# A change to a kernel

A Trainium2 kernel in raw Bass. Each change is traced through the code before it is run; then its result is given, and at the end why.

## The kernel

This version passes the check below. Parts that the changes do not touch are left out, as marked.

~~~python
from collections import namedtuple
from contextlib import ExitStack
import concourse.bass as bass
from concourse import mybir
P = 128
WINDOW = 48
WINDOW_SHARE_BITS = 16
WINDOW_SHARE = -(-(1 << WINDOW_SHARE_BITS) // WINDOW)
TILES = 5
CHUNK = TILES * P
SLOTS = 5
ROW_PAD = SLOTS
# ... lines 13 to 24 left out
Pick = namedtuple("Pick", "slot tile row place")
# ... lines 26 to 30 left out
BATCH_SLOTS = ((0, 1), (2, 3), (4,))
BATCH_OF_SLOT = (0, 0, 1, 1, 2)
Turn = namedtuple("Turn", "half offset")
def number(turn):
    return 2 * turn.half + turn.offset
def odd(turn):
    return turn.offset % 2
def step_on(turn, steps):
    return Turn(turn.half, turn.offset + steps)
def before(turn, even_count, odd_count):
    passed = even_count * ((turn.offset + 1) // 2) + odd_count * (turn.offset // 2)
    return (even_count + odd_count) * turn.half + passed
def spread(ap, count, axis):
    shape = list(ap.shape)
    shape.insert(axis, count)
    return ap.unsqueeze(axis).broadcast_to(shape)
def since(homes, n):
    count = len(homes)
    for back in range(1, count + 1):
        if homes[(n - back) % count] == homes[n]:
            return back
def gnn_kernel(nc, x, src_cols, src_picks, dst_cols, dst_rows, edge16, edge32, w1a, b1a, w1b_t, b1b,
               w2a, b2a, w2b, b2b, eps, out):
    N, D = x.shape
    EDGE_ROWS = edge16.shape[1]
    D_EDGE = EDGE_ROWS // TILES
    PICK_ROW = P - D
    CHUNKS = edge16.shape[0]
    H1 = b1a.shape[0]
    H2 = b2a.shape[0]
    NP = 125
    BLOCKS = N // NP
    ITERS = CHUNKS // SLOTS
    SUMS = H1 + 1
    H2C = H2 + 1
    R_PAD = 64
    PSUM_COLS = 512
    LN_BLOCKS = 20
    LN_STEPS = BLOCKS // LN_BLOCKS
    GROUP = P // D
    GROUPS = BLOCKS // GROUP
    STEP_GROUPS = LN_BLOCKS // GROUP
# ... lines 73 to 79 left out
    SUMMANDS = 2 * D + 2
    OUT_PARTS = 5
    LATE_ENDS = (20, 40, 60, 80, 92, 100)
    PLACES = ITERS * PICK_ROWS
    SUM_COLS = max(N + 2 * WINDOW, P * BLOCKS)
    WIDES = 3
# ... lines 86 to 91 stand in the diff
    assert PITCH * D <= PSUM_COLS and EDGE_ROWS < PICK_ROW and PIECE <= PITCH == BLOCKS - (PIECES - 1) * PIECE
    assert all(block * PIECE_SHARE >> PIECE_SHARE_BITS == block // PIECE for block in range(BLOCKS))
    assert all(end % BATCH == 0 for end in LATE_ENDS) and LATE_ENDS[-1] == BLOCKS and PAIRS * NP <= PSUM_COLS and BATCHES % OUT_PARTS == 0 and BATCH * P <= PSUM_COLS
    projected_rows = nc.dram_tensor("projected_rows", [N, H1], F32, kind="Internal").ap()
    hidden_rows = nc.dram_tensor("hidden_rows", [N, D], F32, kind="Internal").ap()
    base_rows = nc.dram_tensor("base_rows", [ITERS, ROW_PAD], I32, kind="Internal").ap()
# ... lines 98 to 100 left out
    with ExitStack() as ctx:
        def sb(name, shape, dt=F32, scope=None):
            return (scope or ctx).enter_context(nc.sbuf_tensor(name, shape, dt))
        def sem(name):
            return ctx.enter_context(nc.semaphore(name))
# ... lines 106 to 110 left out
        sums = sb("sums", [P, SUM_COLS])
        w_edge = sb("w_edge", [P, TILES, H1])
# ... lines 113 to 115 left out
        w_out = sb("w_out", [P, GROUP, D])
# ... lines 117 to 146 left out
        def slots_of(parity):
            return slice(parity * SLOTS, (parity + 1) * SLOTS)
        def edge_r(k, parity):
            return edges[:, parity * SLOTS + k, :].rearrange("p (t d) -> p t d", d=D)
        def edge_t(k, parity):
            return edges[:, parity * SLOTS + k, 0:P]
        gathered = [sb(f"gathered{k}", [P, TILES, H1]) for k in range(SLOTS)]
        messages = sb("messages", [P, SLOTS * TILES, SUMS])
# ... lines 155 to 161 stand in the diff
        opened = sem("opened")
        ramps_ready = sem("ramps_ready")
        destinations_in = sem("destinations_in")
        mean_weights_in = sem("mean_weights_in")
        late_weights_in = sem("late_weights_in")
# ... lines 167 to 184 left out
        assert SCRATCH <= SUM_COLS
# ... lines 186 to 194 left out
        def move_rows(engine, to, of, done):
            for rows in SPLIT_ROWS:
                engine.dma_start(to(rows), of(rows)).then_inc(done, 16)
        ROWS_MOVED = 16 * len(SPLIT_ROWS)
        def rows_of_batch(picks, b):
            rows = [pick.row for pick in picks if pick.slot in BATCH_SLOTS[b]]
            return slice(min(rows), max(rows) + 1)
# ... lines 202 to 205 left out
        def ln_blocks(step):
            return slice(step * LN_BLOCKS, (step + 1) * LN_BLOCKS)
# ... lines 208 to 212 left out
        def centre(dve, step, s, blocks_of=ln_blocks):
# ... lines 214 to 219 left out
            nc.vector.tensor_tensor(hidden[0:NP, b, :], nodes[0:NP, b, :], spread(mean, D, 2),
                                    ALU.subtract).then_inc(s["centred"], 1)
        def add_squares(dve, squares, step, s, blocks_of=ln_blocks):
# ... lines 223 to 226 left out
        def scale(dve, step, s, blocks_of=ln_blocks):
# ... lines 228 to 232 left out
            nc.vector.scalar_tensor_tensor(out=hidden[0:NP, b, :], in0=hidden[0:NP, b, :], scalar=0.0,
                                           in1=spread(inverse_root, D, 2), op0=ALU.max,
                                           op1=ALU.mult).then_inc(s["normed"], 1)
        def square(act, squares, step, s, blocks_of=ln_blocks):
# ... lines 237 to 240 left out
        def root(act, step, s, blocks_of=ln_blocks):
# ... lines 242 to 245 left out
        def piece_blocks(j):
            return slice(j * PIECE, BLOCKS if j == PIECES - 1 else (j + 1) * PIECE)
# ... lines 248 to 250 left out
        def segments(blocks):
            for j in range(PIECES):
                piece = piece_blocks(j)
                first, last = max(piece.start, blocks.start), min(piece.stop, blocks.stop)
                if first < last:
                    yield j, slice(first - piece.start, last - piece.start), slice(first - blocks.start, last - blocks.start)
# ... lines 257 to 268 left out
        def subtract_high(engine, blocks, high, p):
            for j, of_piece, of_step in segments(blocks):
                whole_blocks = slice(blocks.start + of_step.start, blocks.start + of_step.stop)
# ... lines 272 to 282 left out
        def gathered_rows(k, row):
            flat = gathered[k][:, :, :].rearrange("p t n -> p (t n)")[:, 0:TILES * row]
            return flat.rearrange("p (t n) -> p t n", n=row)
# ... lines 286 to 288 left out
            return range(step * STEP_GROUPS, (step + 1) * STEP_GROUPS)
        def borrowed_steps(flat, s):
            return flat[:, s * LN_BLOCKS * D:(s + 1) * LN_BLOCKS * D].rearrange("p (b f) -> p b f", f=D)
        def prepare(scope):
            squares, masked = [borrowed_steps(sums[:, 0:SCRATCH_EDGES], s) for s in range(2)], borrowed_steps(
                sums[:, 0:SCRATCH_EDGES], 2)
# ... lines 295 to 300 stand in the diff
            sources_in = sem("sources_in")
            diagonals_in = sem("diagonals_in")
            diagonals_clear = sem("diagonals_clear")
            ident_clear = sem("ident_clear")
            ident_ready = sem("ident_ready")
            counted = sem("counted")
# ... lines 307 to 312 left out
            turned_copied = sem("turned_copied")
# ... lines 314 to 318 left out
            rows_out = [sem(f"rows_out{k}") for k in range(ROW_SLOTS)]
            ln_eps_ready = sem("ln_eps_ready")
            division = sem("division")
            codes_ready = sem("codes_ready")
            places_ready = sem("places_ready")
            codes_turned = sem("codes_turned")
# ... lines 325 to 330 stand in the diff
            def by_scalar(g):
                step, n = divmod(g, STEP_GROUPS)
                return n in (1, 3) if step < CODE_STEP else n < STEP_GROUPS - 1
            def moved(g):
                count = sum(by_scalar(h) == by_scalar(g) for h in range(g + 1))
                return (moved_by_scalar if by_scalar(g) else moved_by_vector), count
            def copy_projected(copy, on, g, done):
# ... lines 338 to 340 left out
                copy(projected[0:NP, g % ROW_SLOTS, :, :],
                     bank[2 + g % 2][0:NP, 0:GROUP * H1].rearrange("p (j n) -> p j n", n=H1)).then_inc(done, 1)
            with nc.Block() as block:
                @block.sync
                def _(sp):
                    def load_nodes(step):
                        move_rows(sp, lambda rows: nodes[rows, ln_blocks(step), :],
                                  lambda rows: x_view[rows, ln_blocks(step), :], x_in[step])
# ... lines 349 to 351 left out
                    for j in range(GROUP):
                        sp.dma_start(w_msg[j * D:(j + 1) * D, j, :], w1a[0:D, :]).then_inc(diagonals_in, 16)
# ... lines 354 to 356 left out
                    sp.dma_start(w1b_ext_t[0:H1, 0:H1], w1b_t).then_inc(mean_weights_in, 16)
                    sp.dma_start(w1b_ext_t[0:H1, H1:SUMS], b1b.unsqueeze(1)).then_inc(mean_weights_in, 16)
                    sp.dma_start(w2a_low[0:H1, :], w2a[D:D + H1, :]).then_inc(mean_weights_in, 16)
                    sp.dma_start(sources[:, :, :], src_cols).then_inc(sources_in, 16)
                    for g in range(GROUPS):
                        done, count = moved(g)
                        sp.wait_ge(done, count)
                        move_rows(sp, lambda rows: projected_view[rows, g * GROUP:(g + 1) * GROUP, :],
                                  lambda rows: projected[rows, g % ROW_SLOTS, :, :], rows_out[g % ROW_SLOTS])
                        if g % STEP_GROUPS == 2:
                            k = g // STEP_GROUPS
                            move_rows(sp, lambda rows: by_iter[rows, k, :], lambda rows: dst_rows[rows, k, :], rows_in)
                        if g == TURN_CODES_AFTER + 1:
                            sp.wait_ge(codes_copied, 2)
                            move_rows(sp, lambda rows: owner_rows[rows, :, :], lambda rows: owner_in[rows, :, :],
# ... lines 372 to 375 left out
                def _(act):
                    def copy_turned(g):
                        act.wait_ge(turned, g + 1)
                        if g >= 2:
                            act.wait_ge(self_products, g - 1)
                        nc.scalar.copy(hidden_t[:, g % 2, 0:NP], bank[g % 2][:, 0:NP]).then_inc(turned_copied, 1)
                    def copy_self(g):
                        act.wait_ge(self_products, g + 1)
# ... lines 384 to 394 stand in the diff
                    for step in range(LEAD):
                        square(act, squares[step % 2], step, norm)
                    for step in range(LEAD):
                        root(act, step, norm)
                    for step in range(LN_STEPS):
                        ahead = step + LEAD
                        for n, g in enumerate(groups_of(step)):
# ... lines 402 to 412 left out
                            if g == TURN_CODES_AFTER:
                                act.wait_ge(codes_turned, 2)
                                nc.scalar.copy(owner_in[0:ITERS, 0:FIRST_CODES, :].rearrange("p r e -> p (r e)"),
                                               bank[6][0:ITERS, 0:FIRST_CODES * P]).then_inc(codes_copied, 1)
                                nc.scalar.copy(owner_in[0:ITERS, FIRST_CODES:PICK_ROWS, :].rearrange("p r e -> p (r e)"),
                                               bank[7][0:ITERS, 0:(PICK_ROWS - FIRST_CODES) * P]
# ... lines 419 to 426 left out
                def _(pool):
                    nc.gpsimd.memset(w_msg[:, :, :], 0.0).then_inc(diagonals_clear, 1)
                    nc.gpsimd.memset(w_self[:, :, :], 0.0).then_inc(diagonals_clear, 1)
                    nc.gpsimd.memset(w_out[:, :, :], 0.0).then_inc(diagonals_clear, 1)
                    nc.gpsimd.memset(w_edge[:, :, :], 0.0).then_inc(diagonals_clear, 1)
# ... lines 432 to 444 left out
                    nc.gpsimd.memset(w_mean[H1:SUMS, H2:H2C], 1.0).then_inc(tail_fills, 1)
                    pool.wait_ge(tail_fills, 1)
                    nc.gpsimd.memset(sums[:, SCRATCH:SUM_COLS], 0.0).then_inc(tail_fills, 1)
                    for k in range(SLOTS):
                        nc.gpsimd.memset(message[k][:, :, H1:SUMS], 1.0).then_inc(tail_fills, 1)
# ... lines 450 to 454 left out
                def _(pe):
                    pe.wait_ge(ident_ready, 1)
                    def turn(g):
                        pe.wait_ge(normed, g * GROUP // LN_BLOCKS + 1)
                        if g >= 2:
                            pe.wait_ge(turned_copied, g - 1)
                        nc.tensor.transpose(bank[g % 2][:, 0:NP],
                                            hidden[0:NP, g * GROUP:(g + 1) * GROUP, :].rearrange("p b f -> p (b f)"),
                                            ident[0:NP, 0:NP]).then_inc(turned, 1)
                    turn(0)
                    for g in range(GROUPS):
                        if g + 1 < GROUPS:
# ... lines 467 to 478 stand in the diff
                        nc.tensor.matmul(bank[4 + g % 2][0:NP, 0:GROUP * H2], hidden_t[:, g % 2, 0:NP],
                                         w_self[:, :, :].rearrange("p j n -> p (j n)"), start=True,
                                         stop=True).then_inc(self_products, 1)
                        if g == TURN_CODES_AFTER - 1:
                            pe.wait_ge(codes_ready, 1)
                            for pick in sorted(PICK_TABLE, key=lambda pick: pick.row):
                                first = pick.row < FIRST_CODES
                                to = bank[6] if first else bank[7]
                                column = (pick.row if first else pick.row - FIRST_CODES) * P
                                turn_codes = nc.tensor.transpose(to[0:ITERS, column:column + P],
                                                                 codes[:, :, pick.place], ident[:, :])
                                if pick.row in (FIRST_CODES - 1, PICK_ROWS - 1):
                                    turn_codes.then_inc(codes_turned, 1)
                @block.vector
                def _(dve):
# ... lines 494 to 524 left out
                        dve.wait_ge(division, 10)
                        nc.vector.scalar_tensor_tensor(out=whole.bitcast(F32), in0=rest, scalar=float(PIECES),
                                                       in1=picked_source, op0=ALU.mult, op1=ALU.add
                                                       ).then_inc(codes_ready, 1)
                    def place():
                        nc.vector.scalar_tensor_tensor(out=places[:, :, :].rearrange("p i r -> p (i r)"),
# ... lines 531 to 536 stand in the diff
                    nc.vector.tensor_copy(window_f[:, :], window_i[:, :])
                    nc.vector.tensor_scalar(minus_piece[:, :], piece_i[:, :], -1.0, None, ALU.mult)
                    for step in range(LEAD):
                        dve.wait_ge(x_in[step], ROWS_MOVED)
                        centre(dve, step, norm)
                    for step in range(LEAD):
                        add_squares(dve, squares[step % 2], step, norm)
                        scale(dve, step, norm)
                    for step in range(LN_STEPS):
                        ahead = step + LEAD
                        for n, g in enumerate(groups_of(step)):
# ... lines 548 to 564 left out
                            if step == CODE_STEP + 1 and n == 2:
                                place()
# ... lines 567 to 572 left out
        def sum_near_windows(layer, scope):
            width, row, table = (SUMS, H1, projected_rows) if layer == 0 else (2 * D, D, hidden_rows)
# ... lines 575 to 577 left out
            added = sem(f"added{layer}")
            indexed = sem(f"indexed{layer}")
            laid_out = sem(f"laid_out{layer}")
            rectified = sem(f"rectified{layer}")
# ... lines 582 to 606 left out
            if layer:
# ... lines 608 to 614 left out
                message_parts = sb("message_parts", [P, SLOTS, TILES, SUMMANDS], F32R, scope=scope)
                onehot_r = sb("onehot_r", [P, SLOTS, TILES, WINDOW], F32R, scope=scope)
            owner_hot = sb(f"owner_hot{layer}", [P, PIECES * PICKS[1] * P], F32R, scope=scope)
# ... lines 618 to 630 left out
            def owners_of(turn):
                return owner_homes[odd(turn) if layer else 0]
            def wait_for_owners(act, turn):
                if layer == 0:
                    act.wait_ge(owners_in[0][0], 16 * number(turn) + 16)
                else:
                    act.wait_ge(owners_in[1][odd(turn)], 16 * (turn.half + turn.offset // 2) + 16)
            placed_halves = placed_flat.rearrange("p (s f b) -> p s f b", s=2, f=D)
            placed_rows = [placed_halves[:, half, :, :] for half in range(2)]
            def batch_hot(b, parity):
                first = PIECES * P * sum(pick.slot < BATCH_SLOTS[b][0] for pick in picks[1])
                rows = rows_of_batch(picks[parity], b)
                return owner_hot[0:NP, first:first + PIECES * P * (rows.stop - rows.start)]
            def pick_hot(pick, j, parity):
                b = BATCH_OF_SLOT[pick.slot]
                hots = batch_hot(b, parity).rearrange("p (j s e) -> p j s e", j=PIECES, e=P)
                return hots[:, j, pick.row - rows_of_batch(picks[parity], b).start, :]
            if layer == 0:
                LOOK, SELECT = 3, 3
                edge_home = [k % 3 for k in range(SLOTS)]
                pick_home = [5 + n % 2 for n in range(ROUND)]
                wide_home = [0, 1, 2, 0, 1] * 2
            else:
# ... lines 654 to 659 stand in the diff
            def window_home(k, turn):
                return window_banks[(odd(turn) + k) % 2]
            placed_home = [n % 2 for n in range(ROUND)]
            ramp = {home: bank[home][:, PSUM_COLS - WINDOW:PSUM_COLS] for home in window_banks}
            GEN_STEP = (0, 1, 3) if layer == 0 else (0, 2, 4)
            piece_order = [PIECES - 1, *range(PIECES - 1)]
            products_of_a_pick = [(j, part) for j in piece_order for part in (part_high, part_low)]
            def picks_of(k, turn):
                return [n for n, pick in enumerate(picks[odd(turn)]) if pick.slot == k]
            def tiles_in(k, parity):
                return TILES - sum(pick.slot == k for pick in picks[parity])
            def picks_before(turn):
                return before(turn, *PICKS)
            def place_in_round(n, turn):
                return n + (PICKS[0] if odd(turn) else 0)
            def out_blocks(part):
                return slice(part * BLOCKS // OUT_PARTS, (part + 1) * BLOCKS // OUT_PARTS)
            def picks_ahead(k, turn):
                if layer == 0:
                    return sum(pick.slot < k - 1 for pick in picks[odd(turn)]) - (k == 0)
                return sum(pick.slot < k for pick in picks[odd(turn)])
# ... lines 681 to 684 left out
            with nc.Block(no_gpsimd_drain=True) as block:
                @block.sync
                def _(sp):
                    def exchange_bounds():
# ... lines 689 to 695 left out
                        sp.dma_start(bases[:, :], base_rows.rearrange("i s -> (i s)").unsqueeze(0)
                                     ).then_inc(bounds_in, 16)
                        sp.dma_start(fars[:, :], far_rows.rearrange("i s -> (i s)").unsqueeze(0)
                                     ).then_inc(bounds_in, 16)
                    if layer == 0:
                        sp.dma_start(edges[0:EDGE_ROWS, slots_of(0), 0:P],
# ... lines 702 to 711 left out
                    if layer == 0:
# ... lines 713 to 716 left out
                        for j in range(2):
                            sp.dma_start(w_out[j * R_PAD:j * R_PAD + H2, j, :], w2b).then_inc(late_weights_in, 16)
                            sp.dma_start(w_out[j * R_PAD + H2:j * R_PAD + H2C, j, :],
                                         b2b.unsqueeze(0)).then_inc(late_weights_in, 16)
# ... lines 721 to 724 left out
                    else:
                        def load_second_next(turn):
                            i = number(turn)
                            sp.wait_ge(squares_up, NBATCHES * i + NBATCHES)
                            load_owners(i + 2, owners_of(turn), owners_in[1][odd(turn)])
                        with sp.Fori(0, HALVES - 1) as half:
                            load_second_next(Turn(half, 0))
                            load_second_next(Turn(half, 1))
                        load_second_next(Turn(0, ITERS - 3))
                    if layer:
                        for part in range(OUT_PARTS):
                            sp.wait_ge(joined, (part + 1) * BATCHES // OUT_PARTS)
                            move_rows(sp, lambda rows: out_view[rows, out_blocks(part), :],
                                      lambda rows: nodes[rows, out_blocks(part), :], stored)
                        sp.wait_ge(stored, ROWS_MOVED * OUT_PARTS)
                @block.gpsimd
                def _(pool):
                    def gathers(k, turn, first=False):
                        i = number(turn)
                        pool.wait_ge(rectified, SLOTS * i + (k + 1))
# ... lines 745 to 748 left out
                        for t in range(tiles_in(k, odd(turn))):
                            if t == tiles_in(k, odd(turn)) // 2 and not first:
                                pool.wait_ge(halves_summed, picks_before(turn) + (picks_ahead(k, turn) + 1))
                                pool.sem_inc(opened, 1)
                            pool.indirect_dma_start(
                                gathered_rows(k, row)[:, t, :], None, table,
                                bass.IndirectOffsetOnAxis(ap=index(k, odd(turn))[:, t:t + 1], axis=0)
# ... lines 756 to 758 left out
                    with pool.Fori(0, HALVES) as half:
                        for offset in (1, 2):
                            for k in range(SLOTS):
                                gathers(k, Turn(half, offset))
                @block.tensor
                def _(pe):
                    def sum_pieces(n, turn):
                        pick, home = picks[odd(turn)][n], place_in_round(n, turn)
                        pe.wait_ge(owners_hot[BATCH_OF_SLOT[pick.slot]], number(turn) + 1)
                        pe.wait_ge(pieces_placed, picks_before(turn) + (n + ROUND + 1 - since(pick_home, home)))
                        for m, (j, part) in enumerate(products_of_a_pick):
                            rows = piece_of(part, j)
                            last = nc.tensor.matmul(
                                bank[pick_home[home]][:, 0:PITCH * D].rearrange(
                                    "p (f b) -> p f b", b=PITCH)[:, :, 0:rows.shape[2]],
                                pick_hot(pick, j, odd(turn)), rows,
# ... lines 775 to 777 left out
                        last.then_inc(pieces_summed, 1)
                    def turn_pick(n, turn):
                        pe.wait_ge(picked, picks_before(turn) + (n + ROUND + 1))
                        pe.wait_ge(picks_copied, picks_before(turn) + (n + ROUND))
                        nc.tensor.transpose(bank[7][:, 0:P], wide_rows[wide_home[place_in_round(n, turn)]][:, :],
                                            ident[:, :]).then_inc(picks_turned, 1)
# ... lines 784 to 793 stand in the diff
                        pe.wait_ge(rectified, SLOTS * i + (k + SLOTS + 1))
                        pe.wait_ge(hot, SLOTS * i + (k + 1))
                        pe.wait_ge(summed, SLOTS * i + (k + SLOTS + 1 - len(window_banks)))
                        for t in range(TILES):
                            last = nc.tensor.matmul(bank[window_home(k, turn)][0:summands, 0:WINDOW],
                                                    summand(k, t), onehot[k][:, t, :],
# ... lines 800 to 820 left out
                    if layer == 0:
# ... lines 822 to 824 left out
                        nc.tensor.matmul(bank[window_banks[1]][0:SUMS, 0:H2], w1b_ext_t[0:H1, :], w2a_low[0:H1, :],
# ... lines 826 to 836 left out
                    with pe.Fori(0, HALVES - 1) as half:
                        chunks(Turn(half, 1))
                        chunks(Turn(half, 2))
# ... lines 840 to 842 left out
                    if layer:
                        pe.wait_ge(summed, SLOTS * ITERS + SLOTS)
                        for q in range(BATCHES):
                            if q >= len(bank):
                                pe.wait_ge(joined, q - len(bank) + 1)
                            for j in range(BATCH):
                                last = nc.tensor.transpose(bank[q % len(bank)][0:NP, j * P:(j + 1) * P],
# ... lines 850 to 852 left out
                def _(act):
                    def make_hots(b, turn):
# ... lines 855 to 858 left out
                        whole_batch = batch_hot(b, odd(turn))
                        hots = whole_batch.rearrange("p (j e) -> p j e", j=PIECES)
                        rows = owners_of(turn)[0:NP, rows_of_batch(picks[odd(turn)], b), :].rearrange("p r e -> p (r e)")
                        for j in range(PIECES):
                            last = nc.scalar.activation(hots[:, j, :], rows, ACT.Square,
# ... lines 864 to 866 left out
                        nc.scalar.activation(whole_batch, whole_batch.bitcast(F32), ACT.Relu, bias=1.0,
                                             scale=-1.0).then_inc(owners_hot[b], 1)
                    def copy_pick(n, turn):
                        act.wait_ge(picks_turned, picks_before(turn) + (n + ROUND + 1))
                        slot = picks[odd(turn)][n].slot
                        act.wait_ge(multiplied, SLOTS * number(turn) + (slot + 1))
                        nc.scalar.copy(edge_t(slot, odd(turn))[PICK_ROW:P, :], bank[7][PICK_ROW:P, 0:P]
                                       ).then_inc(picks_copied, 1)
                    def rectify(k, turn):
                        i = number(turn)
                        act.wait_ge(windows, SLOTS * i + (k + 1))
                        if layer:
                            act.wait_ge(rows_split, SLOTS * i + (k + 1))
                            nc.scalar.activation(message_parts[:, k, :, 0:2 * D], message[k][:, :, 0:2 * D],
                                                 ACT.Relu).then_inc(rectified, 1)
                        else:
                            act.wait_ge(added, SLOTS * i + (k + SLOTS + 1))
# ... lines 884 to 890 stand in the diff
                        i, slots = number(turn), slots_of(odd(turn))
                        if layer == 0:
                            act.dma_start(edges[0:EDGE_ROWS, slots, 0:P],
                                          edge16[bass.ds(SLOTS * i, SLOTS), :, :].rearrange("k d e -> d k e")
                                          ).then_inc(edge_in, 16)
# ... lines 896 to 912 left out
                    act.sem_inc(rectified, SLOTS)
# ... lines 914 to 929 left out
                    with act.Fori(0, HALVES) as half:
                        chunks(Turn(half, 0))
                        chunks(Turn(half, 1))
                    chunks(LAST, last=True)
                @block.vector
                def _(dve):
# ... lines 936 to 956 left out
                    def find_offsets():
                        dve.wait_ge(bounds_in, 48)
                        dve.wait_ge(destinations_in, 16)
                        nc.vector.tensor_tensor(offsets, destinations[:, :, :],
                                                spread(base_all[:, :], TILES, 2), ALU.subtract).then_inc(offset_ready, 1)
                        dve.wait_ge(offset_ready, 1)
                    def finish_preparation():
# ... lines 964 to 966 left out
                        nc.vector.tensor_tensor(self_part[0:NP, :, :], self_part[0:NP, :, :],
                                                spread(bias_self[0:NP, :], BLOCKS, 1), ALU.add)
                        dve.wait_ge(farthest, 1)
                        nc.vector.tensor_copy(far_flag[:, :], far_max[:, :])
                    def select(n, turn):
                        pick, place = picks[odd(turn)][n], place_in_round(n, turn)
                        placed = placed_rows[placed_home[place]]
                        done = picks_before(turn)
                        dve.wait_ge(pieces_summed, done + (n + ROUND + 1))
                        dve.wait_ge(picked, done + (n + ROUND + 1 - since(placed_home, place)))
                        dve.wait_ge(laid_out, 2 * number(turn) + 2)
                        nc.vector.scalar_tensor_tensor(
                            out=placed[:, :, :], in0=spread(window_f[:, 0:PITCH], D, 1),
                            scalar=places_now[:, odd(turn), pick.place:pick.place + 1],
                            in1=bank[pick_home[place]][:, 0:PITCH * D].rearrange("p (f b) -> p f b", f=D),
                            op0=ALU.is_equal, op1=ALU.mult).then_inc(pieces_placed, 1)
                        dve.wait_ge(pieces_placed, done + (n + ROUND + 1))
                        if layer == 0:
                            dve.wait_ge(picks_turned, done + (n + ROUND + 1 - since(wide_home, place)))
                            rows = wide_rows[wide_home[place]][:, PICK_ROW:P]
                        else:
                            dve.wait_ge(rectified, SLOTS * number(turn) + (pick.slot + 1))
                            rows = gathered_rows(pick.slot, row)[:, pick.tile, :]
                        nc.vector.tensor_reduce(rows, placed[:, :, :], AX.X, ALU.add).then_inc(picked, 1)
                    def mark(k, turn):
# ... lines 992 to 994 left out
                        nc.vector.tensor_tensor(
                            onehot[k][:, :, :], spread(ramp[window_home(k, turn)], TILES, 1),
                            spread(offsets_now[:, odd(turn), k, :], WINDOW, 2), ALU.is_equal).then_inc(hot, 1)
                    def add_edges(k, turn):
                        i, counts = number(turn), [16 * tiles_in(k, parity) for parity in range(2)]
# ... lines 1000 to 1013 stand in the diff
                        rows = gathered_rows(k, row)
                        high, low_rest = message[k][:, :, 0:D], message[k][:, :, D:2 * D]
                        dve.wait_ge(added, SLOTS * i + (k + SLOTS + 1))
                        nc.vector.tensor_scalar(high.bitcast(I32), rows.bitcast(I32), HIGH_BITS, HIGH_BITS,
                                                ALU.arith_shift_right, ALU.logical_shift_left
                                                ).then_inc(rows_masked, 1)
                        dve.wait_ge(rows_masked, SLOTS * i + (k + 1))
                        nc.vector.tensor_tensor(low_rest, rows, high, ALU.subtract).then_inc(rows_split, 1)
# ... lines 1022 to 1024 left out
                    def add_window(k, turn, base):
# ... lines 1026 to 1028 left out
                        nc.vector.tensor_tensor(sums[0:width, bass.ds(base, WINDOW)],
                                                sums[0:width, bass.ds(base, WINDOW)],
                                                bank[window_home(k, turn)][0:width, 0:WINDOW],
                                                ALU.add).then_inc(summed, 1)
                    def lay_out(turn):
                        i, parity = number(turn), odd(turn)
# ... lines 1035 to 1039 left out
                    def next_indices(turn):
                        nc.vector.tensor_copy(indices[:, odd(turn), :, :],
# ... lines 1042 to 1060 left out
                    for home in ramp:
                        nc.vector.tensor_copy(ramp[home], window_f[:, :]).then_inc(ramps_ready, 1)
                    dve.sem_inc(added, SLOTS)
# ... lines 1064 to 1074 left out
                    if layer == 0:
                        dve.wait_ge(w_mean_made, 1)
                        nc.vector.tensor_copy(w_mean[0:SUMS, 0:H2], bank[window_banks[1]][0:SUMS, 0:H2]
# ... lines 1078 to 1088 left out
                    with dve.Fori(0, HALVES - 1) as half:
                        chunks(Turn(half, 1))
                        chunks(Turn(half, 2))
# ... lines 1092 to 1096 left out
                    def join(q, half, done):
                        b = slice(q * BATCH, (q + 1) * BATCH)
                        turned_rows = bank[q % len(bank)][0:NP, 0:BATCH * P].rearrange("p (b n) -> p b n", n=P)
                        nc.vector.tensor_tensor(nodes[0:NP, b, :], nodes[0:NP, b, :],
                                                turned_rows[:, :, half * D:(half + 1) * D], ALU.add).then_inc(done, 1)
# ... lines 1102 to 1109 left out
        def sum_far_windows(layer):
            width, row, table = (SUMS, H1, projected_rows) if layer == 0 else (D, D, hidden_rows)
# ... lines 1112 to 1116 left out
            added, moved, hot, window = far_added, far_moved, far_hot, far_window
# ... lines 1118 to 1121 left out
            def chunk_messages(i, k):
                chunk = SLOTS * i + k
                with nc.Block() as block:
                    @block.sync
                    def _(sp):
                        sp.dma_start(index(0, 0), src_cols[:, bass.ds(chunk, 1), :].rearrange("p o t -> p (o t)")
                                     ).then_inc(staged, 16)
                        if layer == 0:
                            sp.dma_start(edge_t(0, 0)[0:EDGE_ROWS, :], edge16[bass.ds(chunk, 1), :, :].rearrange(
# ... lines 1131 to 1135 left out
                    def _(pool):
                        pool.wait_ge(staged, 16)
                        for t in range(TILES):
                            pool.indirect_dma_start(
                                gathered_rows(0, row)[:, t, :], None, table,
                                bass.IndirectOffsetOnAxis(ap=index(0, 0)[:, t:t + 1], axis=0)
                            ).then_inc(gather_in[k], 16)
                    @block.tensor
# ... lines 1144 to 1151 stand in the diff
                        act.wait_ge(added, 1)
                        nc.scalar.activation(message[0][:, :, 0:row], gathered_rows(0, row), ACT.Relu)
                    @block.vector
                    def _(dve):
                        nc.vector.tensor_copy(far_offset[:, :], offsets[:, bass.ds(chunk, 1), :].rearrange(
                            "p o t -> p (o t)"))
                        dve.wait_ge(gather_in[k], 16 * TILES * i + (gathers_done[k] + 16 * TILES))
                        if layer == 0:
                            dve.wait_ge(multiplied, 1)
                            other = bank[0][:, 0:TILES * H1].rearrange("p (t n) -> p t n", n=H1)
                        else:
                            dve.wait_ge(edge_in, 16)
                            other = edge_r(0, 0)
                        nc.vector.tensor_tensor(gathered_rows(0, row), gathered_rows(0, row), other,
                                                ALU.add).then_inc(added, 1)
                clear(staged, edge_in, multiplied, added)
            def add_window(base, w):
                with nc.Block() as block:
                    @block.vector
                    def _(dve):
# ... lines 1172 to 1174 left out
                        nc.vector.tensor_tensor(far_onehot, spread(window_f[:, :], TILES, 1),
                                                spread(far_offset[:, :], WINDOW, 2), ALU.is_equal).then_inc(hot, 1)
                        dve.wait_ge(window, 1)
                        first = nc.s_assert_within(base + w * WINDOW, 0, N - 1 + WINDOW)
                        nc.vector.tensor_tensor(sums[0:width, bass.ds(first, WINDOW)],
                                                sums[0:width, bass.ds(first, WINDOW)],
                                                bank[3][0:width, 0:WINDOW], ALU.add)
                    @block.tensor
                    def _(pe):
                        pe.wait_ge(hot, 1)
                        for t in range(TILES):
                            last = nc.tensor.matmul(bank[3][0:width, 0:WINDOW], message[0][:, t, 0:width],
# ... lines 1187 to 1206 left out
        def update_nodes(scope):
            inverse = sb("inverse", [P, 2, BATCH], scope=scope)
            update = sb("update", [P, AHEAD, BATCH, R_PAD], scope=scope)
            update_t = sb("update_t", [P, 2, PAIRS, P], scope=scope)
# ... lines 1211 to 1222 left out
            turned_copied = sem("turned_copied1")
# ... lines 1224 to 1235 left out
            def late_blocks(step):
                return slice(LATE_ENDS[step - 1] if step else 0, LATE_ENDS[step])
            TURN, OUTPUT = AHEAD, AHEAD + 2
            def blocks(q):
                return slice(q * BATCH, (q + 1) * BATCH)
            with nc.Block(no_gpsimd_drain=True) as block:
                @block.tensor
                def _(pe):
                    def mean(q):
                        if q >= AHEAD:
                            pe.wait_ge(scaled, q - AHEAD + 1)
                        for j in range(BATCH):
                            last = nc.tensor.matmul(bank[q % AHEAD][0:NP, j * P:(j + 1) * P],
# ... lines 1249 to 1251 left out
                    def turn(q):
# ... lines 1253 to 1255 left out
                        if q >= 2:
                            pe.wait_ge(turned_copied, q - 1)
                        for j in range(PAIRS):
                            last = nc.tensor.transpose(
                                bank[TURN + q % 2][:, j * NP:(j + 1) * NP],
# ... lines 1261 to 1266 left out
                    for q in range(BATCHES):
                        if q + 1 < BATCHES:
                            turn(q + 1)
                        pe.wait_ge(turned_copied, q + 1)
                        if q >= 2:
                            pe.wait_ge(advanced, q - 1)
                        for j in range(PAIRS):
                            last = nc.tensor.matmul(bank[OUTPUT + q % 2][0:NP, j * P:(j + 1) * P],
# ... lines 1275 to 1281 left out
                def _(act):
                    def rectify(q):
                        act.wait_ge(shifted, q + 1)
                        nc.scalar.activation(update[0:NP, q % AHEAD, :, 0:H2], update[0:NP, q % AHEAD, :, 0:H2],
                                             ACT.Relu).then_inc(updates, 1)
                    def clear_sums(q):
                        act.wait_ge(means, q + 1)
                        nc.scalar.copy(sums[0:2 * D, 0:N].rearrange("f (p b) -> f p b", b=BLOCKS)[:, :, blocks(q)],
                                       spread(zero_col[0:2 * D, 0:1].broadcast_to([2 * D, NP]), BATCH, 2))
# ... lines 1291 to 1296 left out
                    for q in range(BATCHES):
# ... lines 1298 to 1302 left out
                        nc.scalar.copy(update_t[:, q % 2, :, 0:NP],
                                       bank[TURN + q % 2][:, 0:PAIRS * NP].rearrange("p (j n) -> p j n", n=NP)
                                       ).then_inc(turned_copied, 1)
# ... lines 1306 to 1317 left out
                def _(dve):
                    def first_layer(q):
                        s = q % AHEAD
                        dve.wait_ge(means, q + 1)
                        view = bank[s][0:NP, 0:BATCH * P].rearrange("p (b n) -> p b n", n=P)
# ... lines 1323 to 1329 left out
                        nc.vector.tensor_tensor(update[0:NP, s, :, 0:H2], view[:, :, 0:H2],
                                                spread(inverse[0:NP, 1, :], H2, 2), ALU.mult).then_inc(scaled, 1)
# ... lines 1332 to 1346 left out
                    for q in range(BATCHES):
# ... lines 1348 to 1351 left out
                        nc.vector.tensor_tensor(by_pair, by_pair,
                                                bank[OUTPUT + q % 2][0:NP, 0:PAIRS * P].rearrange(
# ... lines 1354 to 1371 left out
                def _(sp):
                    load_owners(0, owner_in, owners_in[1][0])
                    for step in range(LATE_STEPS):
                        sp.wait_ge(normed, step + 1)
                        move_rows(sp, lambda rows: hidden_view[rows, late_blocks(step), :],
                                  lambda rows: hidden[rows, late_blocks(step), :], hidden_out)
# ... lines 1378 to 1386 left out
        with ExitStack() as own:
            self_part = sb("self_part", [P, BLOCKS, H2], scope=own)
            with ExitStack() as scope:
                prepare(scope)
            with ExitStack() as scope:
                sum_near_windows(0, scope)
                sum_far_windows(0)
            with ExitStack() as scope:
                update_nodes(scope)
        with ExitStack() as scope:
            sum_far_windows(1)
            sum_near_windows(1, scope)
def kernel(**inputs):
# ... lines 1400 to 1405 left out
    arrays = {
# ... lines 1407 to 1413 left out
        "w1a": a["L0_gnn_w1a"], "b1a": a["L0_gnn_b1a"], "w1b_t": a["L0_gnn_w1b"].T, "b1b": a["L0_gnn_b1b"],
# ... lines 1415 to 1425 left out
~~~

## The check

Each version is built for the chip and then run in the instruction-level simulator with its race detector on. The run must end, and the outputs must be finite and agree with the reference within bounds. A version can fail by a data race, a semaphore race, a deadlock, NaN or inf, wrong values, a read of memory that it has not written, or a refusal by the build. The simulator fills memory that was never written with NaN and refuses most reads of bytes that still belong to an earlier tile. The race detector takes semaphore waits and drains, with what follows from them, as order. Queue order serves between TensorE's matmuls and transposes, except in the row-tile case below; on another engine it does not order a compute instruction's write after an earlier compute instruction's read, whatever the distance. It also counts as data races, when nothing orders them, two engines on one PSUM bank and 32-partition quadrant, reads included; two matmuls from different row tiles of one tiling mode into one bank and quadrant; and two Pool instructions in which different Q7 cores both read or both write the same 16 partitions, the cores being counted from each operand's start partition. A wait on an engine's compute instruction covers its earlier compute instructions. Most reads of SBUF or PSUM bytes last written under another tensor's name are refused, padding included.

## Change 1, to the kernel above

~~~diff
--- before.py
+++ after.py
@@ -86,6 +86,7 @@
     SPLIT_ROWS = (slice(0, 112), slice(112, NP))
     assert ITERS == NP and 2 * D <= SUMS
     assert NP * BLOCKS == N and ITERS * SLOTS == CHUNKS and LN_BLOCKS * LN_STEPS == BLOCKS
+    assert TILES // 2 * D_EDGE == 32 and TILES % 2
     assert GROUP * GROUPS == BLOCKS and BATCH * BATCHES == BLOCKS and LN_BLOCKS % BATCH == 0
     assert (WINDOW - 1) * WINDOW_SHARE < 1 << WINDOW_SHARE_BITS and ITERS < P and H2C <= R_PAD and BATCH * H2C <= PSUM_COLS
     assert PIECES >= 3 and STEP_GROUPS == SLOTS and LN_STEPS >= 3 and PITCH <= WINDOW
@@ -155,7 +156,8 @@
         message = [messages[:, k * TILES:(k + 1) * TILES, :] for k in range(SLOTS)]
         owner_in = sb("owner_in", [P, PICK_ROWS, P])
         wide_rows = [sb(f"wide_rows{s}", [P, P]) for s in range(WIDES)]
-        bank = [ctx.enter_context(nc.psum_tensor(f"bank{k}", [P, PSUM_COLS], F32)) for k in range(8)]
+        banks = ctx.enter_context(nc.psum_tensor("banks", [P, 8 * PSUM_COLS], F32))
+        bank = [banks[:, k * PSUM_COLS:(k + 1) * PSUM_COLS] for k in range(8)]
         gathers_in = [[sem(f"gather_in{layer}_{k}") for k in range(SLOTS)] for layer in range(2)]
         bounds_in = sem("bounds_in")
         rows_in = sem("rows_in")
@@ -295,6 +297,8 @@
             w_msg = sb("w_msg", [P, GROUP, H1], scope=scope)
             w_self = sb("w_self", [P, GROUP, H2], scope=scope)
             projected = sb("projected", [P, ROW_SLOTS, GROUP, H1], scope=scope)
+            bias_row = sb("bias_row", [1, GROUP, H1], scope=scope)
+            one_row = sb("one_row", [1, NP], scope=scope)
             hidden_t = sb("hidden_t", [P, 2, P], scope=scope)
             x_in = [sem(f"x_in{step}") for step in range(LN_STEPS)]
             edge_weights_in = sem("edge_weights_in")
@@ -325,6 +329,8 @@
             codes_copied = sem("codes_copied")
             N_DIAGONALS = 2 * GROUP
             N_EDGE_WEIGHTS = TILES + 2
+            bias_in = sem("bias_in")
+            ones_ready = sem("ones_ready")
             LEAD = 2
             CODE_STEP = LN_STEPS - 2
             TURN_CODES_AFTER = GROUPS - 3
@@ -384,11 +390,12 @@
                         nc.scalar.copy(self_part[0:NP, g * GROUP:(g + 1) * GROUP, :],
                                        bank[4 + g % 2][0:NP, 0:GROUP * H2].rearrange("p (j n) -> p j n", n=H2)
                                        ).then_inc(self_copied, 1)
+                    act.dma_start(bias_row[:, :, :], spread(b1a.unsqueeze(0), GROUP, 1)).then_inc(bias_in, 16)
                     act.wait_ge(diagonals_clear, 4)
                     for t in range(TILES):
                         act.dma_start(w_edge[t * D_EDGE:(t + 1) * D_EDGE, t, :], w1a[D:D + D_EDGE, :]
                                       ).then_inc(edge_weights_in, 16)
-                    act.dma_start(w_edge[EDGE_ROWS:EDGE_ROWS + 1, :, :], spread(b1a.unsqueeze(0), TILES, 1)
+                    act.dma_start(w_edge[EDGE_ROWS:EDGE_ROWS + 1, TILES - 1, :], b1a.unsqueeze(0)
                                   ).then_inc(edge_weights_in, 16)
                     act.dma_start(w_edge[PICK_ROW:P, TILES - 1, :], w1a[0:D, :]).then_inc(edge_weights_in, 16)
                     act.wait_ge(ln_eps_ready, 1)
@@ -467,12 +474,16 @@
                             turn(g + 1)
                         if g == 0:
                             pe.wait_ge(diagonals_in, 16 * N_DIAGONALS)
-                        pe.wait_ge(turned_copied, g + 1)
+                            pe.wait_ge(bias_in, 16)
+                            pe.wait_ge(ones_ready, 1)
                         if g >= 2:
                             done, count = moved(g - 2)
                             pe.wait_ge(done, count)
+                        nc.tensor.matmul(bank[2 + g % 2][0:NP, 0:GROUP * H1], one_row[:, :],
+                                         bias_row[:, :, :].rearrange("p j n -> p (j n)"), start=True, stop=False)
+                        pe.wait_ge(turned_copied, g + 1)
                         nc.tensor.matmul(bank[2 + g % 2][0:NP, 0:GROUP * H1], hidden_t[:, g % 2, 0:NP],
-                                         w_msg[:, :, :].rearrange("p j n -> p (j n)"), start=True,
+                                         w_msg[:, :, :].rearrange("p j n -> p (j n)"), start=False,
                                          stop=True).then_inc(products, 1)
                         if g >= 2:
                             pe.wait_ge(self_copied, g - 1)
@@ -531,6 +542,7 @@
                                                        in0=picked_source, scalar=float(-PIECE), in1=block_of,
                                                        op0=ALU.mult, op1=ALU.add).then_inc(places_ready, 1)
                     nc.vector.memset(ln_eps[:, :], LN_EPS).then_inc(ln_eps_ready, 1)
+                    nc.vector.memset(one_row[:, :], 1.0).then_inc(ones_ready, 1)
                     nc.vector.memset(zero_col[:, :], 0.0)
                     nc.vector.memset(edges[64:PICK_ROW, :, 0:P], 1.0)
                     dve.wait_ge(counted, 2)
@@ -654,6 +666,20 @@
                 LOOK, SELECT = 2, 1
                 pick_home = [0, 1, 2, 5, 6, 7, 0, 1, 2, 5, 6, 7, 2, 5]
             window_banks = (3, 4)
+            FRONT = TILES // 2
+            FRONT_ROWS = FRONT * D_EDGE
+            FRONT_HOMES = (((0, 0), (1, 1)), ((1, 0), (2, 1)), ((0, 1), (2, 0)))
+            def front_start(k, half):
+                home, place = FRONT_HOMES[edge_home[k]][half]
+                return home * PSUM_COLS + place * FRONT * H1
+            def front_product(k, half):
+                start = front_start(k, half)
+                return banks[:, start:start + FRONT * H1]
+            def both_fronts(k):
+                start, step = front_start(k, 0), front_start(k, 1) - front_start(k, 0)
+                return banks[:, start:start + 2 * step].rearrange("p (s c) -> p s c", s=2)[:, :, 0:FRONT * H1]
+            def last_product(k):
+                return bank[edge_home[k]][:, 2 * FRONT * H1:TILES * H1]
             summands = width if layer == 0 else SUMMANDS
             def summand(k, t):
                 return message[k][:, t, 0:width] if layer == 0 else message_parts[:, k, t, :]
@@ -784,10 +810,14 @@
                     def edge_products(k, turn):
                         i = number(turn)
                         pe.wait_ge(edge_in, 16 * i + 16)
+                        pe.wait_ge(rectified, SLOTS * i + (k + SLOTS + 1 - since(edge_home, k)))
+                        for half in range(2):
+                            rows = slice(half * FRONT_ROWS, (half + 1) * FRONT_ROWS)
+                            nc.tensor.matmul(front_product(k, half), edge_t(k, odd(turn))[rows, :],
+                                             w_edge[rows, half * FRONT:(half + 1) * FRONT, :].rearrange(
+                                                 "p t n -> p (t n)"), start=True, stop=True)
                         pe.wait_ge(picks_copied, picks_before(turn) + (picks_of(k, turn)[0] + ROUND + 1))
-                        pe.wait_ge(rectified, SLOTS * i + (k + SLOTS + 1 - since(edge_home, k)))
-                        nc.tensor.matmul(bank[edge_home[k]][:, 0:TILES * H1], edge_t(k, odd(turn)),
-                                         w_edge[:, :, :].rearrange("p t n -> p (t n)"),
+                        nc.tensor.matmul(last_product(k), edge_t(k, odd(turn)), w_edge[:, TILES - 1, :],
                                          start=True, stop=True).then_inc(multiplied, 1)
                     def scatter(k, turn):
                         i = number(turn)
@@ -884,7 +914,7 @@
                             tiles = tiles_in(k, odd(turn))
                             act.wait_ge(multiplied, SLOTS * i + (k + SLOTS + 1))
                             nc.scalar.activation(message[k][:, TILES - 1, 0:row],
-                                                 bank[edge_home[k]][:, (TILES - 1) * H1:TILES * H1], ACT.Relu)
+                                                 last_product(k), ACT.Relu)
                             nc.scalar.activation(message[k][:, 0:tiles, 0:row], gathered_rows(k, row)[:, 0:tiles, :],
                                                  ACT.Relu).then_inc(rectified, 1)
                     def load_edges(turn):
@@ -1000,14 +1030,13 @@
                         dve.wait_ge(gather_in[k], before(turn, *counts) + counts[odd(turn)])
                         if layer == 0:
                             dve.wait_ge(multiplied, SLOTS * i + (k + SLOTS + 1))
-                            tiles = tiles_in(k, odd(turn))
-                            other = bank[edge_home[k]][:, 0:tiles * H1].rearrange("p (t n) -> p t n", n=H1)
+                            other = both_fronts(k)
+                            rows = gathered_rows(k, row)[:, 0:2 * FRONT, :].rearrange("p (s t) n -> p s (t n)", s=2)
                         else:
                             dve.wait_ge(edge_in, 16 * i + 16)
                             dve.wait_ge(picked, picks_before(turn) + (picks_of(k, turn)[-1] + ROUND + 1))
-                            tiles = TILES
                             other = edge_r(k, odd(turn))
-                        rows = gathered_rows(k, row)[:, 0:tiles, :]
+                            rows = gathered_rows(k, row)
                         nc.vector.tensor_tensor(rows, rows, other, ALU.add).then_inc(added, 1)
                     def split_rows(k, turn):
                         i = number(turn)
@@ -1144,8 +1173,8 @@
                     def _(pe):
                         if layer == 0:
                             pe.wait_ge(edge_in, 16)
-                            nc.tensor.matmul(bank[0][:, 0:TILES * H1], edge_t(0, 0)[0:EDGE_ROWS + 1, :],
-                                             w_edge[0:EDGE_ROWS + 1, :, :].rearrange("p t n -> p (t n)"),
+                            nc.tensor.matmul(bank[0][:, 0:TILES * H1], edge_t(0, 0)[0:EDGE_ROWS, :],
+                                             w_edge[0:EDGE_ROWS, :, :].rearrange("p t n -> p (t n)"),
                                              start=True, stop=True).then_inc(multiplied, 1)
                     @block.scalar
                     def _(act):
~~~

### Trace

1. Hunks in order.
 - An assert fixes `TILES // 2 * D_EDGE == 32`.
 - Eight `bank{k}` tensors become slices of one tensor `banks`.
 - `bias_row`, `one_row`, `bias_in` and `ones_ready` are new.
 - ACT loads `bias_row`, and `w_edge[EDGE_ROWS]` now gets b1a in the last tile only.
 - PE adds a K=1 bias matmul ahead of the projection, which becomes `start=False`. The wait on `moved(g-2)` now precedes `turned_copied`.
 - DVE fills `one_row`.
 - `FRONT_HOMES`, `front_product`, `both_fronts` and `last_product` are new.
 - `edge_products` becomes two 32-row matmuls plus one 128-row matmul. The `rectified` wait moves up and the `picks_copied` wait moves down.
 - ACT's `rectify` reads `last_product`, and DVE's `add_edges` reads `both_fronts`.
 - The far-window product drops the bias row.

2. Numbers. TILES = 5 gives FRONT = 2 and D_EDGE = 16, so EDGE_ROWS = 80 and FRONT_ROWS = 32. H1 is not printed; `2 * D <= SUMS` and five tiles in one bank bound it. With H1 = 64 as illustration, each bank holds place 0 at columns 0:128, place 1 at 128:256 and the last product at 256:320. `banks` takes 8 × 512 × 4 = 16 KiB per partition, exactly PSUM, as the eight tensors did.

3. Is the bias counted once? Gathered tiles 0 to 3 receive it through `projected_rows`, since every projection starts from one_row × bias_row. Tile 4 receives it from `w_edge` row 80, against the ones that `memset(edges[64:PICK_ROW, :, 0:P], 1.0)` leaves there. The far path gathers biased rows and uses only rows 0:80. Each message has one bias.

4. Are the bias operands written before use? PE waits `bias_in` 16 and `ones_ready` 1 at g = 0, before the first K=1 matmul. The DMA is ACT's first printed instruction, and the memset stands beside `ln_eps`. For g = 2 the bank is bank 2, last read by the copy of g = 0, and `moved(0)` is awaited before the bias matmul overwrites it. `start=True` followed by `start=False` on the same columns is the accumulation sequence that the Trainium skill's PSUM page gives.

5. Are the views right? Home 0 starts at 0 and 640, home 1 at 512 and 1152, home 2 at 128 and 1024. Steps are 640, 640 and 896, and the slices end at 1280, 1792 and 1920, inside 4096. `rows` becomes [P, 2, 128], matching `other`. Half 0 carries tiles 0 and 1, half 1 tiles 2 and 3, with w_edge rows 0:32 and 32:64 respectively. Tile 4's product uses all 128 rows, and w_edge is cleared outside its blocks by the Pool memset. Values agree.

6. Do the two halves collide with each other? They are row tiles 0 and 32. Home 0 uses banks 0 and 1, home 1 banks 1 and 2, home 2 banks 0 and 2. The halves of one slot never share a bank.

7. Do neighbouring slots overwrite each other's columns? Each (bank, place) pair occurs once in `FRONT_HOMES`. Bytes are distinct between homes, and reuse of one home is guarded by `since(edge_home, k)`.

8. Is a bank still private to one slot, as before? With edge_home = [0, 1, 2, 0, 1], slot 0 lies in banks 0 and 1, and slot 1 writes bank 1 place 0 and bank 2 place 1. DVE's `add_edges(0)` reads `both_fronts(0)`, including bank 1 columns 128:256. So slot 1's first matmul and slot 0's add touch bank 1, all four quadrants, on two engines.

9. What orders them? `edge_products(1)` waits `edge_in` 16i+16, and `rectified` at 5i + 1 + 6 − since. For k = 1, going back: slot 0 has home 0, slot 4 home 1, so since = 2 and the value is 5i+5. The count begins with `act.sem_inc(rectified, SLOTS)`, so 5i+5 means every slot of turn i−1. Slot 0 of turn i would bring 5i+6, so its add is not covered. For i = 0 the seed alone satisfies the wait.

10. Other slots. k = 2: since = 5, value 5i+3; home 2 writes bank 2 while slot 1's add may read bank 2 place 1. k = 3: since = 3, value 5i+6, which is slot 0; home 0 writes bank 0 while slot 2 may still read bank 0 place 1. k = 4: value 5i+7, slot 1; it writes bank 1 while slot 3 may read bank 1. At the turn's edge, slot 0 waits 5(i+1)+4, slot 3, yet writes bank 1, which slot 4's add reads. Every neighbouring pair shares a bank.

11. Could another wait close this? `picks_copied` now follows the two front matmuls, so it cannot guard them. `add_edges(0)` itself waits on `multiplied` of slot 0 and on gathers, so it runs after PE has finished slot 0 and is free for slot 1. `scatter(0)` would wait `rectified` 5i+6 and so cover the add, if issued before `edge_products(1)`. The calling order on PE is left out. Three rotating homes with reuse distances of 2 to 5 and `LOOK, SELECT = 3, 3` imply products running ahead of the scatter. A lead of one slot already leaves the add unordered. Waits of `turn_pick` or `sum_pieces` from the hidden schedule might intervene; the printed ones follow select, pick copies and `owners_hot`, not `added`.

12. A second effect in bank 1: slot 0's half 1 is row tile 32, and slot 1's half 0 is row tile 0, in one bank. Between them stands the 128-row `last_product`. Its treatment as order is uncertain, so this is a weaker candidate of the same class.

13. Remaining places. ACT reads `last_product(k)` from the home's bank, and that bank also receives neighbouring fronts: bank 1 for slot 1 receives slot 3's half 1 after a wait for slot 0 only. This repeats the fault with ACT as the reader. The edge rows 0:64 read early do not meet copy_pick's rows PICK_ROW:P. No cycle arises from the moved waits: slot k's fronts need only earlier rectifications.

14. Weighing. Arithmetic, shapes and preparation hold. The reuse wait was made for one bank per slot, while each bank now serves two homes' fronts. The Trainium skill's PSUM page says different addresses in one bank and quadrant still collide. The forecast is a data race by PSUM bank conflict between PE and DVE in layer 0, with the hidden issue order as the remaining doubt.

Verdict before the run: it fails with a data race (chance of passing: 21 in 100).

### Result

The version failed with a data race.

~~~text
PsumBankConflict: PSUM bank conflict (core 0): PE WRITE(banks) and the earlier PE WRITE(banks) both use PSUM bank 1, partitions 0-31, and nothing orders them: the earlier instruction is PE instruction #154 and engine PE is only synchronized with PE instructions through #151. PSUM collision: two Tensor Engine matmuls from different row tiles (stationary operands at SBUF partitions 32 and 0, tiling mode 32x128) write the same PSUM bank quadrant (partitions 0-127 and 0-127) without ordering. The PE array runs different row tiles of one tiling mode concurrently; on trn2 this is NRT error 1004 (PSUM_COLLISION) at 4 or more fp32 columns per matmul and silently wrong sums at 1-2 columns.
Prior Instruction I-1257 :  PE Matmult out=[dt.float32@banks_set+704:[[4096, 128], [1, 192]]] in=[dt.float32@w_edge_set+15552:[[480, 32], [1, 192]], dt.float32@edges_set+51200:[[1600, 32], [1, 128]]] start_tensor_calc=True stop_tensor_calc=True tile_size=(32, 128) tile_position=(32, 0) 
Current Instruction I-1279 :  PE Matmult wait:S[rectified0]>=5 out=[dt.float32@banks_set+512:[[4096, 128], [1, 192]]] in=[dt.float32@w_edge_set:[[480, 32], [1, 192]], dt.float32@edges_set+160:[[1600, 32], [1, 128]]] start_tensor_calc=True stop_tensor_calc=True tile_size=(32, 128) tile_position=(0, 0) 
~~~

## Trying a fix

Step 12 holds: I-1257 (slot 0, row tile 32, column 704) and I-1279 (slot 1, row tile 0, column 512) meet in bank 1; `rectified0>=5` is the seed. Steps 8 to 10 hold too. One bank per slot and one 64-row front matmul remove both clashes.

~~~diff
--- before.py
+++ after.py
@@ -668,15 +668,9 @@
             window_banks = (3, 4)
             FRONT = TILES // 2
-            FRONT_ROWS = FRONT * D_EDGE
-            FRONT_HOMES = (((0, 0), (1, 1)), ((1, 0), (2, 1)), ((0, 1), (2, 0)))
-            def front_start(k, half):
-                home, place = FRONT_HOMES[edge_home[k]][half]
-                return home * PSUM_COLS + place * FRONT * H1
-            def front_product(k, half):
-                start = front_start(k, half)
-                return banks[:, start:start + FRONT * H1]
+            FRONT_ROWS = 2 * FRONT * D_EDGE
+            def front_product(k):
+                return bank[edge_home[k]][:, 0:2 * FRONT * H1]
             def both_fronts(k):
-                start, step = front_start(k, 0), front_start(k, 1) - front_start(k, 0)
-                return banks[:, start:start + 2 * step].rearrange("p (s c) -> p s c", s=2)[:, :, 0:FRONT * H1]
+                return front_product(k).rearrange("p (s c) -> p s c", s=2)
             def last_product(k):
                 return bank[edge_home[k]][:, 2 * FRONT * H1:TILES * H1]
@@ -812,9 +806,7 @@
                         pe.wait_ge(edge_in, 16 * i + 16)
                         pe.wait_ge(rectified, SLOTS * i + (k + SLOTS + 1 - since(edge_home, k)))
-                        for half in range(2):
-                            rows = slice(half * FRONT_ROWS, (half + 1) * FRONT_ROWS)
-                            nc.tensor.matmul(front_product(k, half), edge_t(k, odd(turn))[rows, :],
-                                             w_edge[rows, half * FRONT:(half + 1) * FRONT, :].rearrange(
-                                                 "p t n -> p (t n)"), start=True, stop=True)
+                        nc.tensor.matmul(front_product(k), edge_t(k, odd(turn))[0:FRONT_ROWS, :],
+                                         w_edge[0:FRONT_ROWS, 0:2 * FRONT, :].rearrange("p t n -> p (t n)"),
+                                         start=True, stop=True)
                         pe.wait_ge(picks_copied, picks_before(turn) + (picks_of(k, turn)[0] + ROUND + 1))
                         nc.tensor.matmul(last_product(k), edge_t(k, odd(turn)), w_edge[:, TILES - 1, :],
~~~

Each front now starts at row tile 0, and fronts and last product share one bank private to the slot, so the `since(edge_home, k)` wait again covers DVE and ACT reads. The zeros of `w_edge` keep the 64-row product exact. No wait is added, so no new cycle. The 64-row front and the 128-row product share a bank, but not a tiling mode. A fault in the hidden schedule is the remaining risk. Chance of passing: 87 in 100.

The patched version passed the check.

The run confirms that the patched version passes; it was not run on a chip. It does not show that the PE and DVE clash of steps 8 to 10 would have occurred. "Steps 8 to 10 hold too" is too wide: step 8's "columns 128:256" are 192:384 with H1 = 96, which follows from the 192 columns that the message gives for a front of two tiles. The patch cures the fault and adds no wait. It gives up the two 32-row tiles and any overlap between them.

## Why change 1 failed

The rule that decides is in the check's text and the Trainium skill's PSUM page: different row tiles of one tiling mode must not write one bank and quadrant unordered, and separate columns do not help. Before the change the edge product of each slot was one 128-row matmul, so these products had no two row tiles that could meet.

Harm on a chip from this pair is unclear: the message gives error 1004 at 4 or more fp32 columns per matmul, but a 128-row matmul stands between these two.

The trace in hindsight. The forecast of a data race was right, but its leading cause was not the reported one. Step 14's "between PE and DVE" is false as a forecast of the message: the pair is PE with PE, which step 12 ranks "a weaker candidate".

Step 5's "Steps are 640, 640 and 896" rests on step 2's illustration of H1 = 64; with 96 they are 704, 704 and 832, the ends are 1408, 1920 and 1856, and the rows are [P, 2, 192]. They still fit.

Step 11 guessed at the left-out call order. The result likely settles it: a preceding `scatter(0)`, waiting for `rectified` 6, would have synchronized #154. Step 12's doubt is settled for the checker: the 128-row matmul adds no order. The conflict between PE and DVE was not reported; the patched version closes it by giving each slot one bank, which `since(edge_home, k)` guards.

To carry over. When matmuls from different row tiles of one tiling mode write the same bank and quadrant, check for a wait that orders each write after the other row tile's earlier write there; disjoint columns, or a full-height matmul between them, did not count as order here.
